# A change to a kernel

A Trainium2 kernel in Tile for eight cores. Each change is traced through the code before it is run; then its result is given, and at the end why.

## The inputs

From the reference program:

~~~python
kernel_name = 'mk_sandwich_d1_jaxref_r8_f4ca7e'
~~~

The reference program's inputs, by name, type and shape, before any split over the cores:

~~~text
L0_attn_x: bfloat16 [8, 512, 128]
L0_attn_w_q: bfloat16 [16, 64, 128]
L0_attn_w_k: bfloat16 [16, 64, 128]
L0_attn_w_v: bfloat16 [16, 64, 128]
L0_attn_w_o: bfloat16 [1024, 128]
L0_ffn_wqkv: bfloat16 [2, 128, 1536]
L0_ffn_q_scale: bfloat16 [2, 64]
L0_ffn_k_scale: bfloat16 [2, 64]
L0_ffn_wo: bfloat16 [2, 512, 128]
L0_ffn_ln_g: bfloat16 [2, 128]
L0_ffn_ln_b: bfloat16 [2, 128]
L0_ffn_w1: bfloat16 [2, 128, 682]
L0_ffn_b1: bfloat16 [2, 682]
L0_ffn_w2: bfloat16 [2, 341, 128]
L0_ffn_b2: bfloat16 [2, 128]
~~~

## The kernel

This version passes the check below. Lines that stand in the diff are not repeated here, as marked.

~~~python
import math
import numpy as np
import ml_dtypes
import concourse.bass as bass
from concourse import mybir
BF = mybir.dt.bfloat16
F32 = mybir.dt.float32
AF = mybir.ActivationFunctionType
OP = mybir.AluOpType
AX = mybir.AxisListType
T = 512
HID = 341
SET_E = "natural_log_exp_and_others"
SET_G = "gelu_and_others"
def input_shard_spec():
    return {"L0_attn_x": (("core_a", "core_b", "hbm"), None, None)}
def _const_mats():
    eye = np.eye(128, dtype=np.float64)
    cen = eye - 1.0 / 128
    cl = cen.copy()
    cl[64:] = 0
    cu = cen.copy()
    cu[:64] = 0
    ones = np.full((128, 128), 1.0 / 128)
    brow = np.zeros((128, 128))
    brow[0] = 1
    brow[32] = 1
    blk = np.zeros((128, 2))
    blk[:64, 0] = 1
    blk[64:, 1] = 1
    key = np.arange(128)[:, None]
    q = np.arange(64)[None, :]
# ... lines 33 to 42 stand in the diff
    half = np.arange(0, dh, 2, dtype=np.float32)
    inv = (1.0 / 10000.0 ** (half / dh)).astype(np.float32)
    t = np.arange(T, dtype=np.float32)
    fr = t[:, None] * inv[None, :]
    fr = np.concatenate([fr, fr], axis=-1).astype(np.float64)
    base = ((half + 0.4 * dh) / (1.4 * dh)).astype(np.float64)
    power = (t.astype(np.float64) - T // 2) / 32.0
    sc = base[None, :] ** power[:, None]
    sc = np.concatenate([sc, sc], axis=-1)
    sgn = np.where(np.arange(dh) < 32, -1.0, 1.0)
    a = np.stack([np.cos(fr) * sc, np.cos(fr) / sc], axis=1)
    b = np.stack([np.sin(fr) * sc * sgn, np.sin(fr) / sc * sgn], axis=1)
    a = a.reshape(4, 128, 2, 64).transpose(1, 0, 2, 3).reshape(128, 512)
    b = b.reshape(4, 128, 2, 64).transpose(1, 0, 2, 3).reshape(128, 512)
    return np.concatenate([a, b], axis=1).astype(np.float32)
def kernel(tc, ins, outs):
    nc = tc.nc
    PS = bass.MemoryType.PSUM
    x = ins["L0_attn_x"]
    out = outs[0]
    ca, cb = _const_mats()
    ca_d = nc.inline_tensor(ca, name="const_a")
    cb_d = nc.inline_tensor(cb, name="const_b")
    rope_d = nc.inline_tensor(_rope_tables(), name="const_rope")
# ... lines 67 to 77 stand in the diff
            ld = nc.scalar.preload_act_table_set(table)
            for i in phase["insts"]:
                tc.add_manual_dep(ld.ins, i.ins.name, nosync, reason="table order")
            phase["load"], phase["insts"] = ld, []
        def act(o, i, f, **kw):
            r = nc.scalar.activation(o, i, f, **kw)
            if phase["load"] is not None:
                tc.add_manual_dep(r.ins, phase["load"].ins.name, nosync, reason="table order")
            phase["insts"].append(r)
            return r
        def M(name="psm"):
            return psM.tile([128, 512], F32, name=name, tag="M")
        xT = cst.tile([128, T], BF, name="xT")
        wT = [cst.tile([128, 1024], BF, name=f"w{i}T") for i in range(3)]
        cat = cst.tile([128, ca_d.shape[1]], BF, name="cat")
        cbt = cst.tile([128, cb_d.shape[1]], BF, name="cbt")
        rope = cst.tile([128, 2, 4, 2, 64], F32, name="rope")
        nc.scalar.dma_start(out=cat[:], in_=ca_d[:, :])
        nc.sync.dma_start_transpose(out=xT[:].unsqueeze(1), in_=x[0])
        for wt, nm in zip(wT, ("L0_attn_w_q", "L0_attn_w_k", "L0_attn_w_v")):
            nc.sync.dma_start_transpose(out=wt[:].unsqueeze(1), in_=ins[nm][:, :, :].flatten_outer_dims())
        new_phase(SET_E)
        eye = cat[:, 0:128]
        cen = cat[:, 128:256]
        ones = cat[:, 256:384]
        blk = cat[:, 384:386]
# ... lines 104 to 118 stand in the diff
        b1z = cst.tile([128, 2, 6, 128], BF, name="b1z")
        V1 = cst.tile([128, 4, 16, 65], BF, name="V1")
# ... lines 121 to 173 stand in the diff
        xn = cst.tile([128, T], BF, name="xn")
        QT = cst.tile([128, 8, T], BF, name="QT")
        KT = cst.tile([128, 8, T], BF, name="KT")
        OT = cst.tile([128, 8, T], BF, name="OT")
# ... lines 178 to 183 stand in the diff
            dps = M("xps")
# ... lines 185 to 257 stand in the diff
                    for j in range(2):
                        for par in range(2):
                            hl = 2 * j + par
                            nc.tensor.matmul(
                                O[:, hl * 65:hl * 65 + 65],
                                lhsT=P[:, par, bi, j, :],
                                rhs=V1[:, kb, 4 * qd + hl, :],
# ... lines 265 to 293 stand in the diff
                o = 32 * hf
                s2 = qk_s[:, l, :, 32 - o:64 - o].unsqueeze(1).to_broadcast([128, 4, 2, 32])
                nc.gpsimd.tensor_tensor(tabB[:, l, :, :, o:o + 32], rope[:, 1, :, :, o:o + 32], s2, OP.mult)
        def prep_ffn(l):
            if l == 0:
                nc.vector.tensor_copy(vecf[:], vecs[:])
            for ag in range(2):
                dst = w1g[:, l, 3 * ag:3 * ag + 3].rearrange("p a b -> p (a b)")[:, 0:HID]
                nc.gpsimd.tensor_scalar(dst, w1[:, l, ag * HID:(ag + 1) * HID], vecf[:, 0, l:l + 1], None, OP.mult)
                bps = M("b1ps")
                nc.tensor.matmul(bps[0:1, 0:HID], lhsT=vecs[:, 1, l:l + 1], rhs=w1[:, l, ag * HID:(ag + 1) * HID], start=True, stop=True)
                full = wk.tile([1, HID], F32, name="b1full")
                nc.vector.tensor_tensor(full[:], bps[0:1, 0:HID], b1r[:, l, ag * HID:(ag + 1) * HID], OP.add)
# ... lines 307 to 320 stand in the diff
            ap = M("aps")
            for p in range(8):
                nc.tensor.matmul(ap[:, :n], lhsT=wo1c[:, p, :], rhs=OT[:, p, cs], start=(p == 0), stop=(p == 7))
            rs = ln_rs(ap[:, :n], n)
# ... lines 325 to 421 stand in the diff
                p = M("gp")
                for ci in range(3):
                    s = slice(ci * 128, (ci + 1) * 128)
                    nc.tensor.matmul(p[:, s], lhsT=b1z[:, l, 3 * ag + ci], rhs=brow, start=True, stop=False)
                    nc.tensor.matmul(p[:, s], lhsT=w1g[:, l, 3 * ag + ci], rhs=hn[:], start=False, stop=True)
# ... lines 427 to 494 stand in the diff
~~~

## The check

Each version is built for the chip and then run in the instruction-level simulator with its race detector on. The run must end, and the outputs must be finite and agree with the reference within bounds. A version can fail by a data race, a semaphore race, a deadlock, NaN or inf, wrong values, a read of memory that it has not written, or a refusal by the build. The simulator fills memory that was never written with NaN and refuses most reads of bytes that still belong to an earlier tile. Tile gives a tile its slot at its first write; tiles of one tag take their slots in the order in which the code first writes them, while other ready work may be reordered; a deadlock over slots is found when the kernel is built. The race detector takes semaphore waits and drains, with what follows from them, as order. Queue order serves between TensorE's matmuls and transposes, except in the row-tile case below; on another engine it does not order a compute instruction's write after an earlier compute instruction's read, whatever the distance. It also counts as data races, when nothing orders them, two engines on one PSUM bank and 32-partition quadrant, reads included; two matmuls from different row tiles of one tiling mode into one bank and quadrant; and two Pool instructions in which different Q7 cores both read or both write the same 16 partitions, the cores being counted from each operand's start partition. A wait on an engine's compute instruction covers its earlier compute instructions. Most reads of SBUF or PSUM bytes last written under another tensor's name are refused, padding included.

## Change 1, to the kernel above

~~~diff
--- before.py
+++ after.py
@@ -33,10 +33,14 @@
     ok = (key - q >= 0) & (key - q <= 64)
     m = np.where(ok, 0.0, -1e30)
     m_first = np.where(ok & (key >= 64), 0.0, -1e30)
-    std = np.concatenate([m, m] * 2, axis=1)
-    first = np.concatenate([m_first, m] * 2, axis=1)
+    std = np.concatenate([m, m] * 4, axis=1)
+    first = np.concatenate([m_first, m] * 4, axis=1)
+    el = eye.copy()
+    el[64:] = 0
+    eu = eye.copy()
+    eu[:64] = 0
     a = np.concatenate([eye, cen, ones, blk], axis=1)
-    b = np.concatenate([cl, cu, brow, std, first], axis=1)
+    b = np.concatenate([cl, cu, brow, std, first, el, eu], axis=1)
     return a.astype(ml_dtypes.bfloat16), b.astype(ml_dtypes.bfloat16)
 def _rope_tables():
     dh = 64
@@ -67,11 +71,9 @@
     nosync = mybir.DependencyInfo(mybir.DependencyClass.NoSync, mybir.DependencyReason.DATA)
     with (
         tc.tile_pool(name="cst", bufs=1) as cst,
-        tc.tile_pool(name="wk", bufs=3) as wk,
+        tc.tile_pool(name="wk", bufs=4) as wk,
         tc.tile_pool(name="pp", bufs=6) as pp,
-        tc.tile_pool(name="psS", bufs=2, space=PS) as psS,
-        tc.tile_pool(name="psO", bufs=1, space=PS) as psO,
-        tc.tile_pool(name="psM", bufs=3, space=PS) as psM,
+        tc.tile_pool(name="psM", bufs=8, space=PS) as psM,
     ):
         phase = {"load": None, "insts": []}
         def new_phase(table):
@@ -104,15 +106,16 @@
         cen_l = cbt[:, 0:128]
         cen_u = cbt[:, 128:256]
         brow = cbt[:, 256:384]
-        m_std = cbt[:, 384:640]
-        m_first = cbt[:, 640:896]
+        m_std = cbt[:, 384:896]
+        m_first = cbt[:, 896:1408]
+        eye_l = cbt[:, 1408:1536]
+        eye_u = cbt[:, 1536:1664]
         wqkv = cst.tile([128, 2, 1536], BF, name="wqkv")
         qk_s = cst.tile([128, 2, 2, 64], BF, name="qk_s")
         wo1 = cst.tile([128, 8, 128], BF, name="wo1")
-        woz = cst.tile([128, 2, 2, 4, 128], BF, name="woz")
+        wo = cst.tile([128, 2, 4, 128], BF, name="wo")
         w1 = cst.tile([128, 2, 2 * HID], BF, name="w1")
-        w2z = cst.tile([128, 2, 2, 3, 128], BF, name="w2z")
-        w2f = cst.tile([128, 3, 128], BF, name="w2f")
+        w2 = cst.tile([128, 2, 3, 128], BF, name="w2")
         b1r = cst.tile([1, 2, 2 * HID], BF, name="b1r")
         vecs = cst.tile([128, 3, 2], BF, name="vecs")
         w1g = cst.tile([128, 2, 6, 128], BF, name="w1g")
@@ -121,53 +124,42 @@
         VO = cst.tile([128, 2, 4, 8, 65], BF, name="VO")
         VE = cst.tile([128, 2, 4, 8, 65], BF, name="VE")
         QK = cst.tile([128, 2, 8, 64 + T], BF, name="QK")
-        OTL = cst.tile([128, 2, 4, T + 2], BF, name="OTL")
-        UT = cst.tile([128, 2, 3, T + 2], BF, name="UT")
-        XS0 = cst.tile([128, T + 1], BF, name="XS0")
+        OTL = cst.tile([128, 2, 4, T], BF, name="OTL")
+        UT = cst.tile([128, 2, 3, T], BF, name="UT")
+        XS = [cst.tile([128, T + 1], BF, name=f"XS{i}") for i in range(4)]
         eps = cst.tile([128, 1], F32, name="eps")
         lnb = cst.tile([128, 1], F32, name="lnb")
         nc.vector.memset(eps[:], 1e-5)
         nc.vector.memset(lnb[:], 0.5 * 17 * math.log(2.0))
         nc.gpsimd.memset(V1[:, :, :, 64:65], 1.0)
-        nc.gpsimd.memset(woz[:, :, 0, :, 64:128], 0.0)
-        nc.gpsimd.memset(woz[:, :, 1, :, 0:64], 0.0)
-        nc.gpsimd.memset(w2z[:], 0.0)
-        nc.gpsimd.memset(w2f[:, 2], 0.0)
-        nc.vector.memset(XS0[:], 0.0)
+        nc.gpsimd.memset(w2[64:128, :, 2], 0.0)
+        for t_ in XS:
+            nc.vector.memset(t_[64:128, 0:1], 0.0)
         nc.vector.memset(b1z[:], 0.0)
-        nc.vector.memset(w1g[:], 0.0)
+        nc.vector.memset(w1g[:, :, 2:6:3, 85:128], 0.0)
         sp = nc.sync.dma_start
+        sp(out=wo1[:], in_=ins["L0_attn_w_o"][:, :].rearrange("(k p) d -> p k d", p=128))
         sp(out=wqkv[:, 0], in_=ins["L0_ffn_wqkv"][0])
-        sp(out=wo1[:], in_=ins["L0_attn_w_o"][:, :].rearrange("(k p) d -> p k d", p=128))
         sp(out=cbt[:], in_=cb_d[:, :])
         sp(out=rope[:].rearrange("p a b c d -> p (a b c d)"), in_=rope_d[:, :])
         for i, nm in enumerate(("L0_ffn_q_scale", "L0_ffn_k_scale")):
             sp(out=qk_s[:, :, i, :], in_=ins[nm][:, :].partition_broadcast(128))
-        with nc.allow_non_contiguous_dma(reason="small vectors and half rows"):
+        with nc.allow_non_contiguous_dma(reason="small vectors"):
+            sp(out=wo[:], in_=ins["L0_ffn_wo"][:, :, :].rearrange("l (k p) d -> p l k d", p=128))
+            for i, nm in enumerate(("L0_ffn_ln_g", "L0_ffn_ln_b", "L0_ffn_b2")):
+                sp(out=vecs[:, i, :], in_=ins[nm][:, :].rearrange("l p -> p l"), allow_slow_non_contiguous=True)
+            sp(out=w1[:], in_=ins["L0_ffn_w1"][:, :, :].rearrange("l c n -> c l n"))
+            sp(out=b1r[:], in_=ins["L0_ffn_b1"][:, :].unsqueeze(0))
             for l in range(2):
-                if l == 1:
-                    sp(out=wqkv[:, 1], in_=ins["L0_ffn_wqkv"][1])
-                for h in range(2):
-                    c = slice(64 * h, 64 * h + 64)
-                    sp(out=woz[:, l, h, :, c], in_=ins["L0_ffn_wo"][l].rearrange("(k p) d -> p k d", p=128)[:, :, c])
-                if l == 0:
-                    for i, nm in enumerate(("L0_ffn_ln_g", "L0_ffn_ln_b", "L0_ffn_b2")):
-                        sp(out=vecs[:, i, :], in_=ins[nm][:, :].rearrange("l p -> p l"), allow_slow_non_contiguous=True)
-                    sp(out=w1[:], in_=ins["L0_ffn_w1"][:, :, :].rearrange("l c n -> c l n"))
-                    sp(out=b1r[:], in_=ins["L0_ffn_b1"][:, :].unsqueeze(0))
-                    for h in range(2):
-                        c = slice(64 * h, 64 * h + 64)
-                        sp(out=w2z[:, l, h, 0:2, c], in_=ins["L0_ffn_w2"][l][0:256].rearrange("(k p) d -> p k d", p=128)[:, :, c])
-                        sp(out=w2z[:85, l, h, 2, c], in_=ins["L0_ffn_w2"][l][256:341][:, c])
-                else:
-                    sp(out=w2f[:, 0:2], in_=ins["L0_ffn_w2"][l][0:256].rearrange("(k p) d -> p k d", p=128))
-                    sp(out=w2f[:85, 2], in_=ins["L0_ffn_w2"][l][256:341])
+                sp(out=w2[:, l, 0:2], in_=ins["L0_ffn_w2"][l][0:256].rearrange("(k p) d -> p k d", p=128))
+            sp(out=w2[:85, :, 2], in_=ins["L0_ffn_w2"][:, 256:341].rearrange("l p d -> p l d"))
+            sp(out=wqkv[:, 1], in_=ins["L0_ffn_wqkv"][1])
         def ln_rs(dps, n):
             sq = wk.tile([128, 256], BF, name="lnsq")
             nc.scalar.activation(sq[:, :n], dps, AF.Square)
             vps = M("varps")
             nc.tensor.matmul(vps[:, :n], lhsT=ones, rhs=sq[:, :n], start=True, stop=True)
-            rs = wk.tile([128, 256], F32, name="lnrs", bufs=4)
+            rs = wk.tile([128, 256], F32, name="lnrs")
             act(rs[:, :n], vps[:, :n], AF.Ln, bias=eps[:])
             act(rs[:, :n], rs[:, :n], AF.Exp, scale=-0.5)
             return rs
@@ -178,6 +170,16 @@
         RL = cst.tile([128, 16 + 16, 4], F32, name="RL")
         x1 = cst.tile([128, T], BF, name="x1")
         x1n = cst.tile([128, 4, 128], BF, name="x1n")
+        vecf = cst.tile([128, 3, 2], F32, name="vecf")
+        wo1c = cst.tile([128, 8, 128], BF, name="wo1c")
+        wsum = cst.tile([128, 8], F32, name="wsum")
+        tabA = cst.tile([128, 2, 4, 2, 64], BF, name="tabA")
+        tabB = cst.tile([128, 2, 4, 2, 64], BF, name="tabB")
+        w2c = cst.tile([128, 3, 128], BF, name="w2c")
+        w2s = cst.tile([128, 3], F32, name="w2s")
+        mine = cst.tile([128, 4, 128], BF, name="mine")
+        every = [cst.tile([128, 8, 256], BF, name=f"every{h}") for h in range(2)]
+        st = {"proj": [0, 0], "att": [0] * 4, "step": [0] * 4, "prep": 0}
         def project(h):
             c0 = 256 * h
             cs = slice(c0, c0 + 256)
@@ -185,73 +187,77 @@
             nc.tensor.matmul(dps[:, :256], lhsT=cen, rhs=xT[:, cs], start=True, stop=True)
             rs = ln_rs(dps[:, :256], 256)
             nc.vector.tensor_tensor(xn[:, cs], dps[:, :256], rs[:, :256], OP.mult)
-            k = 0
-            def qk(qd):
-                nonlocal k
+            yield
+            k = h
+            for qd in range(4):
                 for dst, w in ((QT, wT[0]), (KT, wT[1])):
                     ps = M("qkps")
                     p3 = ps[:].rearrange("p (a t) -> p a t", a=2)
                     for i in range(2):
                         p = 2 * qd + i
                         nc.tensor.matmul(p3[:, i, :], lhsT=w[:, p * 128:(p + 1) * 128], rhs=xn[:, cs], start=True, stop=True)
+                    k += 1
                     if k % 2 == 0 and h == 0:
                         nc.scalar.activation(dst[:, 2 * qd:2 * qd + 2, cs], p3, AF.Copy)
                     else:
                         nc.vector.tensor_copy(dst[:, 2 * qd:2 * qd + 2, cs], p3)
-                    k += 1
-            def v(c, i):
-                nonlocal k
-                ps = M("vps")
-                nc.tensor.matmul(ps[:], lhsT=xn[:, c * 128:(c + 1) * 128], rhs=wT[2][:, i * 512:(i + 1) * 512], start=True, stop=True)
-                src = ps[:].rearrange("p (b d) -> p b d", d=64)
-                if k % 2 == 0 and h == 0:
-                    nc.scalar.activation(V1[:, c, 8 * i:8 * i + 8, 0:64], src, AF.Copy)
-                else:
-                    nc.vector.tensor_copy(V1[:, c, 8 * i:8 * i + 8, 0:64], src)
-                k += 1
-            for qd in range(4):
-                qk(qd)
-                v(2 * h + qd % 2, qd // 2)
-        def norm_O(O, idx):
+                if qd % 2 == 0:
+                    i = qd // 2
+                    for c in (2 * h, 2 * h + 1):
+                        ps = M("vps")
+                        nc.tensor.matmul(ps[:], lhsT=xn[:, c * 128:(c + 1) * 128], rhs=wT[2][:, i * 512:(i + 1) * 512], start=True, stop=True)
+                        src = ps[:].rearrange("p (b d) -> p b d", d=64)
+                        if c == 0:
+                            nc.scalar.activation(V1[:, c, 8 * i:8 * i + 8, 0:64], src, AF.Copy)
+                        else:
+                            nc.vector.tensor_copy(V1[:, c, 8 * i:8 * i + 8, 0:64], src)
+                st["proj"][h] = qd + 1
+                yield
+        def norm_O(O, idx, on):
             o3 = O[:, 0:260].rearrange("p (b d) -> p b d", d=65)
             rl = RL[:, idx, :]
             nc.vector.reciprocal(rl.unsqueeze(2), o3[:, :, 64:65])
-            on = wk.tile([128, 256], BF, name="on", bufs=4)
             nc.vector.tensor_tensor(
-                on[:].rearrange("p (b d) -> p b d", d=64), o3[:, :, 0:64],
+                on.rearrange("p (b d) -> p b d", d=64), o3[:, :, 0:64],
                 rl.unsqueeze(2).to_broadcast([128, 4, 64]), OP.mult,
             )
-            tp = psM.tile([128, 2, 128], BF, name="otps", tag="M")
-            for i in range(2):
+        def transposed(on, n):
+            tp = psM.tile([128, n, 128], BF, name="otps", tag="M")
+            for i in range(n):
                 nc.tensor.transpose(tp[:, i, :], on[:, i * 128:(i + 1) * 128], eye)
             return tp
-        def attn1(c):
-            cs = slice(c * 128, (c + 1) * 128)
-            for qd in range(4):
+        quads = [(c, qd) for c in range(4) for qd in range(4)]
+        def attn_lane():
+            while quads:
+                c, qd = quads.pop(0)
+                while st["proj"][0] <= qd or (c >= 2 and st["proj"][1] <= qd):
+                    yield
+                cs = slice(c * 128, (c + 1) * 128)
                 blocks = list(range(c, -1, -1))
                 groups = [blocks[i:i + 2] for i in range(0, len(blocks), 2)]
                 Ps = []
                 for g in groups:
-                    S = psS.tile([128, 2, 512], F32, name="S", tag="S")
+                    S = [M("Se"), M("So")]
                     n = len(g)
                     for bi, kb in enumerate(g):
                         for j in range(2):
                             for par in range(2):
                                 r0 = par * 64
                                 nc.tensor.matmul(
-                                    S[:, par, (bi * 2 + j) * 128:(bi * 2 + j + 1) * 128],
+                                    S[par][:, (bi * 2 + j) * 128:(bi * 2 + j + 1) * 128],
                                     lhsT=KT[r0:r0 + 64, 2 * qd + j, kb * 128:(kb + 1) * 128],
                                     rhs=QT[r0:r0 + 64, 2 * qd + j, cs],
                                     start=True, stop=True,
                                 )
                     P = pp.tile([128, 2, 2, 2, 128], BF, name="P")
-                    act(P[:, :, 0:n].rearrange("p a b j q -> p a (b j q)"), S[:, :, 0:n * 256], AF.Exp, scale=0.125)
-                    if g[0] == c:
-                        for par in range(2):
+                    for par in range(2):
+                        act(P[:, par, 0:n].rearrange("p b j q -> p (b j q)"), S[par][:, 0:n * 256], AF.Exp, scale=0.125)
+                        if g[0] == c:
                             pv = P[:, par, 0]
                             nc.gpsimd.affine_select(pv, pv, pattern=[[0, 2], [1, 128]], compare_op=OP.is_ge, fill=0.0, base=0, channel_multiplier=-1)
                     Ps.append((g, P))
-                O = psO.tile([128, 512], F32, name="O", tag="O")
+                    yield
+                O = M("O")
                 order = [(kb, bi, P) for g, P in Ps for bi, kb in enumerate(g)]
                 order = order[1:] + order[:1]
                 for ki, (kb, bi, P) in enumerate(order):
@@ -265,29 +271,13 @@
                                 start=(ki == 0 and hl == 0), stop=(ki == len(order) - 1),
                                 skip_group_check=True,
                             )
-                tp = norm_O(O, 4 * c + qd)
+                on = wk.tile([128, 256], BF, name="on")
+                norm_O(O, 4 * c + qd, on[:])
+                yield
+                tp = transposed(on, 2)
                 nc.vector.tensor_copy(OT[:, 2 * qd:2 * qd + 2, cs], tp[:])
-        project(0)
-        attn1(0)
-        attn1(1)
-        project(1)
-        vecf = cst.tile([128, 3, 2], F32, name="vecf")
-        wo1c = cst.tile([128, 8, 128], BF, name="wo1c")
-        wsum = cst.tile([128, 8], F32, name="wsum")
-        tabA = cst.tile([128, 2, 4, 2, 64], BF, name="tabA")
-        tabB = cst.tile([128, 2, 4, 2, 64], BF, name="tabB")
-        w2c = cst.tile([128, 3, 128], BF, name="w2c")
-        w2s = cst.tile([128, 3], F32, name="w2s")
-        def prep0():
-            nc.vector.tensor_reduce(wsum[:], wo1[:], AX.X, OP.add)
-            nc.vector.tensor_scalar(wsum[:], wsum[:], 1.0 / 128, None, OP.mult)
-            nc.vector.tensor_tensor(wo1c[:], wo1[:], wsum[:].unsqueeze(2).to_broadcast([128, 8, 128]), OP.subtract)
-            nc.gpsimd.memset(VO[:, :, :, :, 64:65], 1.0)
-            nc.gpsimd.memset(VE[0:64, :, 0], 0.0)
-            nc.gpsimd.memset(QK[:, :, :, 0:64], 0.0)
-            for t_ in (OTL, UT):
-                nc.gpsimd.memset(t_[:, :, :, 0:1], 0.0)
-                nc.gpsimd.memset(t_[:, :, :, T + 1:T + 2], 0.0)
+                st["att"][c] += 1
+                yield
         def prep_tab(l):
             nc.gpsimd.tensor_tensor(tabA[:, l], rope[:, 0], qk_s[:, l].unsqueeze(1).to_broadcast([128, 4, 2, 64]), OP.mult)
             for hf in range(2):
@@ -307,14 +297,44 @@
                 bz = b1z[:, l, 3 * ag:3 * ag + 3].rearrange("p a b -> p (a b)")
                 nc.vector.tensor_copy(bz[0:1, 0:HID], full[:])
                 nc.vector.tensor_tensor(bz[32:33, 0:HID], full[:], bz[0:1, 0:HID], OP.subtract)
-        def prep_w2c():
-            nc.vector.tensor_reduce(w2s[:], w2f[:], AX.X, OP.add)
+                yield
+        def prep():
+            while st["proj"][1] < 1:
+                yield
+            nc.gpsimd.memset(VO[:, :, :, :, 64:65], 1.0)
+            nc.gpsimd.memset(VE[0:64, :, 0], 0.0)
+            nc.gpsimd.memset(QK[:, :, :, 0:64], 0.0)
+            nc.vector.tensor_reduce(wsum[:], wo1[:], AX.X, OP.add)
+            nc.vector.tensor_scalar(wsum[:], wsum[:], 1.0 / 128, None, OP.mult)
+            yield
+            nc.gpsimd.tensor_tensor(wo1c[:], wo1[:], wsum[:].unsqueeze(2).to_broadcast([128, 8, 128]), OP.subtract)
+            prep_tab(0)
+            while st["att"][2] < 2:
+                yield
+            yield from prep_ffn(0)
+            st["prep"] = 1
+            yield from prep_ffn(1)
+            prep_tab(1)
+            st["prep"] = 2
+            nc.vector.tensor_reduce(w2s[:], w2[:, 1], AX.X, OP.add)
             nc.vector.tensor_scalar(w2s[:], w2s[:], 1.0 / 128, None, OP.mult)
-            nc.vector.tensor_tensor(w2c[:], w2f[:], w2s[:].unsqueeze(2).to_broadcast([128, 3, 128]), OP.subtract)
-        prep0()
-        prep_tab(0)
-        attn1(2)
-        attn1(3)
+            yield
+            nc.gpsimd.tensor_tensor(w2c[:], w2[:, 1], w2s[:].unsqueeze(2).to_broadcast([128, 3, 128]), OP.subtract)
+            yield
+            for u in range(4):
+                while st["step"][u] < 4:
+                    yield
+                x1p = psM.tile([128, 128], BF, name="x1p", tag="M")
+                h, j = divmod(u, 2)
+                while st["step"][2 * h + 1] < 4:
+                    yield
+                nc.tensor.transpose(x1p[:], x1[:, 256 * h + j:256 * h + 256:2], eye)
+                nc.vector.tensor_copy(x1n[:, u], x1p[:])
+                yield
+        def skew(dst, u, f):
+            for hp in range(2):
+                r = slice(64 * hp, 64 * hp + 64)
+                f(dst[r, u * 128 + hp:u * 128 + hp + 128], r)
         def resid1(u):
             cs = slice(u * 128, (u + 1) * 128)
             n = 128
@@ -325,97 +345,113 @@
             t1 = wk.tile([128, 128], BF, name="t1")
             nc.vector.tensor_tensor(t1[:], ap[:, :n], rs[:, :n], OP.mult)
             nc.vector.tensor_tensor(x1[:, cs], t1[:], xT[:, cs], OP.add)
+            yield
             dps = M("dps")
             nc.tensor.matmul(dps[:, :n], lhsT=cen, rhs=x1[:, cs], start=True, stop=True)
             rs = ln_rs(dps[:, :n], n)
-            for hp in range(2):
-                r = slice(64 * hp, 64 * hp + 64)
-                nc.vector.tensor_tensor(XS0[r, u * 128 + hp:u * 128 + hp + n], dps[r, :n], rs[r, :n], OP.mult)
-        def local_attn(l, u, XS, XA):
-            cs = slice(u * 128, (u + 1) * 128)
+            skew(XS[0], u, lambda o, r: nc.vector.tensor_tensor(o, dps[r, :n], rs[r, :n], OP.mult))
+            yield
+        def local_attn(l, u, X, XA):
+            c0 = u * 128
+            cs = slice(c0, c0 + 128)
+            SQ = wk.tile([128, 8, 128], BF, name="SQ")
+            for i in range(2):
+                sqp = M("sqp")
+                for b in range(4):
+                    col = i * 512 + b * 128
+                    nc.tensor.matmul(sqp[:, b * 128:(b + 1) * 128], lhsT=wqkv[:, l, col:col + 128], rhs=X[:, cs], start=True, stop=True)
+                nc.scalar.activation(SQ[:, 4 * i:4 * i + 4].rearrange("p a t -> p (a t)"), sqp[:], AF.Square)
+            yield
             vp = M("vp")
-            nc.tensor.matmul(vp[:], lhsT=XS[:, cs], rhs=wqkv[:, l, 1024:1536], start=True, stop=True)
+            nc.tensor.matmul(vp[:], lhsT=X[:, cs], rhs=wqkv[:, l, 1024:1536], start=True, stop=True)
+            ssp = M("ssp")
+            for b in range(8):
+                nc.tensor.matmul(ssp[:, 2 * b:2 * b + 2], lhsT=SQ[:, b, :], rhs=blk, start=True, stop=True)
+            rn = wk.tile([128, 16], F32, name="rn")
+            nc.vector.tensor_scalar(rn[:], ssp[:, 0:16], 1e-24, None, OP.max)
+            act(rn[:], rn[:], AF.Ln, scale=float(2 ** 17))
+            act(rn[:], rn[:], AF.Exp, scale=-0.5, bias=lnb[:])
             nc.scalar.activation(VO[:, l, u, :, 0:64], vp[:].rearrange("p (h d) -> p h d", d=64), AF.Copy)
             nc.sync.dma_start(out=VE[64:128, l, u], in_=VO[0:64, l, u])
             if u < 3:
                 nc.sync.dma_start(out=VE[0:64, l, u + 1], in_=VO[64:128, l, u])
-            for hh in range(2):
-                sqp = M("sqp")
-                for b in range(4):
-                    col = (b // 2) * 512 + (2 * hh + b % 2) * 128
-                    nc.tensor.matmul(sqp[:, b * 128:(b + 1) * 128], lhsT=wqkv[:, l, col:col + 128], rhs=XS[:, cs], start=True, stop=True)
-                SQ = wk.tile([128, 4, 128], BF, name="SQ")
-                nc.scalar.activation(SQ[:].rearrange("p a t -> p (a t)"), sqp[:], AF.Square)
+            yield
+            ms = []
+            for i in range(2):
                 qp = M("qp")
-                for i in range(2):
-                    nc.tensor.matmul(qp[:, i * 256:(i + 1) * 256], lhsT=XS[:, cs], rhs=wqkv[:, l, i * 512 + hh * 256:i * 512 + hh * 256 + 256], start=True, stop=True)
-                for b in range(4):
-                    nc.tensor.matmul(sqp[:, 2 * b:2 * b + 2], lhsT=SQ[:, b, :], rhs=blk, start=True, stop=True)
-                rn = wk.tile([128, 8], F32, name="rn", bufs=4)
-                nc.vector.tensor_scalar(rn[:], sqp[:, 0:8], 1e-24, None, OP.max)
-                act(rn[:], rn[:], AF.Ln, scale=float(2 ** 17))
-                act(rn[:], rn[:], AF.Exp, scale=-0.5, bias=lnb[:])
+                nc.tensor.matmul(qp[:], lhsT=X[:, cs], rhs=wqkv[:, l, i * 512:(i + 1) * 512], start=True, stop=True)
                 qn = wk.tile([128, 8, 64], BF, name="qn")
-                nc.vector.tensor_tensor(qn[:], qp[:].rearrange("p (a d) -> p a d", d=64), rn[:].unsqueeze(2).to_broadcast([128, 8, 64]), OP.mult)
-                q4 = qn[:].rearrange("p (a h) d -> p a h d", a=2)
-                m1 = wk.tile([128, 2, 4, 64], BF, name="m1")
-                m2 = wk.tile([128, 2, 4, 64], BF, name="m2")
-                nc.vector.tensor_tensor(m1[:], q4, tabA[:, l, u].unsqueeze(2).to_broadcast([128, 2, 4, 64]), OP.mult)
+                nc.vector.tensor_tensor(qn[:], qp[:].rearrange("p (a d) -> p a d", d=64), rn[:, 8 * i:8 * i + 8].unsqueeze(2).to_broadcast([128, 8, 64]), OP.mult)
+                m1 = wk.tile([128, 8, 64], BF, name="m1")
+                m2 = wk.tile([128, 8, 64], BF, name="m2")
+                nc.vector.tensor_tensor(m1[:], qn[:], tabA[:, l, u, i].unsqueeze(1).to_broadcast([128, 8, 64]), OP.mult)
                 for hf in range(2):
                     o = 32 * hf
-                    nc.vector.tensor_tensor(m2[:, :, :, o:o + 32], q4[:, :, :, 32 - o:64 - o], tabB[:, l, u, :, o:o + 32].unsqueeze(2).to_broadcast([128, 2, 4, 32]), OP.mult)
+                    nc.vector.tensor_tensor(m2[:, :, o:o + 32], qn[:, :, 32 - o:64 - o], tabB[:, l, u, i, o:o + 32].unsqueeze(1).to_broadcast([128, 8, 32]), OP.mult)
+                ms.append((m1, m2))
+                if i == 0:
+                    yield
+            yield
+            for i in range(2):
                 tp = M("tp")
-                m1f = m1[:].rearrange("p a h d -> p (a h d)")
-                m2f = m2[:].rearrange("p a h d -> p (a h d)")
+                m1f = ms[i][0][:].rearrange("p h d -> p (h d)")
+                m2f = ms[i][1][:].rearrange("p h d -> p (h d)")
                 for b in range(4):
                     s = slice(b * 128, (b + 1) * 128)
                     nc.tensor.matmul(tp[:, s], lhsT=m1f[:, s], rhs=eye, start=True, stop=False)
                     nc.tensor.matmul(tp[:, s], lhsT=m2f[:, s], rhs=eye, start=False, stop=True)
-                nc.scalar.activation(QK[:, l, 4 * hh:4 * hh + 4, 64 + u * 128:64 + (u + 1) * 128], tp[:].rearrange("p (b t) -> p b t", b=4), AF.Copy)
-                S = psS.tile([128, 2, 512], F32, name="SL", tag="S")
-                for par in range(2):
-                    nc.tensor.matmul(S[:, par, 0:256], lhsT=eye, rhs=(m_first if u == 0 else m_std), start=True, stop=False, skip_group_check=True)
-                for j in range(2):
-                    for w in range(2):
-                        for par in range(2):
-                            r0 = par * 64
-                            q0 = u * 128 + w * 64
-                            nc.tensor.matmul(
-                                S[:, par, (j * 2 + w) * 64:(j * 2 + w + 1) * 64],
-                                lhsT=QK[r0:r0 + 64, l, 4 * hh + 2 + j, q0:q0 + 128],
-                                rhs=QK[r0:r0 + 64, l, 4 * hh + j, 64 + q0:128 + q0],
-                                start=False, stop=True, skip_group_check=True,
-                            )
-                P = pp.tile([128, 2, 2, 2, 64], BF, name="PL", bufs=4)
-                act(P[:].rearrange("p a j w q -> p a (j w q)"), S[:, :, 0:256], AF.Exp, scale=8.0)
-                O = psO.tile([128, 512], F32, name="OL", tag="O")
+                nc.scalar.activation(QK[:, l, 4 * i:4 * i + 4, 64 + c0:64 + c0 + 128], tp[:].rearrange("p (b t) -> p b t", b=4), AF.Copy)
+            yield
+            P = pp.tile([128, 2, 4, 2, 64], BF, name="PL")
+            S = [M("Se"), M("So")]
+            for par in range(2):
+                nc.tensor.matmul(S[par][:], lhsT=eye, rhs=(m_first if u == 0 else m_std), start=True, stop=False, skip_group_check=True)
+            for j in range(4):
+                for w in range(2):
+                    for par in range(2):
+                        r0 = par * 64
+                        q0 = c0 + w * 64
+                        nc.tensor.matmul(
+                            S[par][:, (j * 2 + w) * 64:(j * 2 + w + 1) * 64],
+                            lhsT=QK[r0:r0 + 64, l, 4 + j, q0:q0 + 128],
+                            rhs=QK[r0:r0 + 64, l, j, 64 + q0:128 + q0],
+                            start=False, stop=True, skip_group_check=True,
+                        )
+            for par in range(2):
+                act(P[:, par].rearrange("p j w q -> p (j w q)"), S[par][:], AF.Exp, scale=8.0)
+            yield
+            on = wk.tile([128, 512], BF, name="onl")
+            for hh in range(2):
+                O = M("OL")
                 for w in (1, 0):
                     for j in range(2):
                         for par in range(2):
                             hl = 2 * j + par
                             nc.tensor.matmul(
                                 O[w * 64:(w + 1) * 64, hl * 65:hl * 65 + 65],
-                                lhsT=P[:, par, j, w, :],
+                                lhsT=P[:, par, 2 * hh + j, w, :],
                                 rhs=(VO if w else VE)[:, l, u, 4 * hh + hl, :],
                                 start=(hl == 0), stop=True, skip_group_check=True,
                             )
-                t4 = norm_O(O, 16 + 8 * l + 2 * u + hh)
-                nc.vector.tensor_copy(OTL[:, l, 2 * hh:2 * hh + 2, 1 + u * 128:1 + (u + 1) * 128], t4[:])
-            c0, n = u * 128, 128 + (u == 3)
+                norm_O(O, 16 + 8 * l + 2 * u + hh, on[:, hh * 256:(hh + 1) * 256])
+            yield
+            t4 = transposed(on, 4)
+            nc.vector.tensor_copy(OTL[:, l, :, cs], t4[:])
+            yield
             yp = M("yp")
-            nc.tensor.matmul(yp[:, :n], lhsT=eye, rhs=XS[:, c0:c0 + n], start=True, stop=False)
+            n = 128
+            nc.tensor.matmul(yp[:, :n], lhsT=eye_l, rhs=X[:, cs], start=True, stop=False)
+            nc.tensor.matmul(yp[:, :n], lhsT=eye_u, rhs=X[:, c0 + 1:c0 + 129], start=False, stop=False)
             for p in range(4):
-                for hp in range(2):
-                    nc.tensor.matmul(yp[:, :n], lhsT=woz[:, l, hp, p, :], rhs=OTL[:, l, p, 1 - hp + c0:1 - hp + c0 + n], start=False, stop=(p == 3 and hp == 1))
-            nc.vector.tensor_copy(XA[:, c0:c0 + n], yp[:, :n])
-        def ffn_norm(l, u, XA):
+                nc.tensor.matmul(yp[:, :n], lhsT=wo[:, l, p, :], rhs=OTL[:, l, p, cs], start=False, stop=(p == 3))
+            skew(XA, u, lambda o, r: nc.vector.tensor_copy(o, yp[r, :n]))
+            yield
+        def ffn_norm(l, u, XA, hn):
             cs = slice(u * 128, (u + 1) * 128)
             dps = M("fps")
             nc.tensor.matmul(dps[:, :128], lhsT=cen, rhs=XA[:, cs], start=True, stop=True)
             rs = ln_rs(dps[:, :128], 128)
-            hn = wk.tile([128, 128], BF, name="hn", bufs=4)
             nc.vector.tensor_tensor(hn[:], dps[:, :128], rs[:, :128], OP.mult)
-            return hn
         def ffn_gate(l, u, hn):
             ps = []
             for ag in (1, 0):
@@ -427,68 +463,100 @@
                 ps.append(p)
             g = wk.tile([128, 384], BF, name="g")
             act(g[:], ps[0][:, 0:384], AF.Gelu)
-            nc.vector.tensor_tensor(UT[:, l, :, 1 + u * 128:1 + (u + 1) * 128], ps[1][:, 0:384].rearrange("p (a t) -> p a t", a=3), g[:].rearrange("p (a t) -> p a t", a=3), OP.mult)
+            nc.vector.tensor_tensor(UT[:, l, :, u * 128:(u + 1) * 128], ps[1][:, 0:384].rearrange("p (a t) -> p a t", a=3), g[:].rearrange("p (a t) -> p a t", a=3), OP.mult)
         def ffn_out(u, XA, XN):
-            c0, n = u * 128, 128 + (u == 3)
+            c0, n = u * 128, 128
+            cs = slice(c0, c0 + 128)
             yp = M("y2")
-            nc.tensor.matmul(yp[:, :n], lhsT=eye, rhs=XA[:, c0:c0 + n], start=True, stop=False)
+            nc.tensor.matmul(yp[:, :n], lhsT=eye_l, rhs=XA[:, cs], start=True, stop=False)
+            nc.tensor.matmul(yp[:, :n], lhsT=eye_u, rhs=XA[:, c0 + 1:c0 + 129], start=False, stop=False)
             for ci in range(3):
-                for hp in range(2):
-                    nc.tensor.matmul(yp[:, :n], lhsT=w2z[:, 0, hp, ci, :], rhs=UT[:, 0, ci, 1 - hp + c0:1 - hp + c0 + n], start=False, stop=(ci == 2 and hp == 1))
-            nc.vector.tensor_scalar(XN[:, c0:c0 + n], yp[:, :n], vecf[:, 2, 0:1], None, OP.add)
-            if u == 0:
-                nc.vector.memset(XN[64:128, 0:1], 0.0)
-        XA0 = cst.tile([128, T + 1], BF, name="XA0")
-        XN0 = cst.tile([128, T + 1], BF, name="XN0")
-        XA1 = cst.tile([128, T + 1], BF, name="XA1")
+                nc.tensor.matmul(yp[:, :n], lhsT=w2[:, 0, ci, :], rhs=UT[:, 0, ci, cs], start=False, stop=(ci == 2))
+            skew(XN, u, lambda o, r: nc.vector.tensor_scalar(o, yp[r, :n], vecf[r, 2, 0:1], None, OP.add))
         XB = cst.tile([128, T + 1], BF, name="XB")
-        for u in range(4):
-            resid1(u)
-            local_attn(0, u, XS0, XA0)
-        prep_ffn(0)
-        prep_ffn(1)
-        prep_tab(1)
-        prep_w2c()
-        hns = [ffn_norm(0, u, XA0) for u in range(4)]
-        for u in range(4):
-            x1p = psM.tile([128, 128], BF, name="x1p", tag="M")
-            nc.tensor.transpose(x1p[:], x1[:, u * 128:(u + 1) * 128], eye)
-            nc.vector.tensor_copy(x1n[:, u], x1p[:])
-        new_phase(SET_G)
-        for u in range(4):
-            ffn_gate(0, u, hns[u])
-            ffn_out(u, XA0, XN0)
-        new_phase(SET_E)
-        hns = []
-        for u in range(4):
-            local_attn(1, u, XN0, XA1)
-            hns.append(ffn_norm(1, u, XA1))
-            c0, n = u * 128, 128 + (u == 3)
-            nc.gpsimd.tensor_scalar(XB[:, c0:c0 + n], XA1[:, c0:c0 + n], vecf[:, 2, 1:2], None, OP.add)
-        new_phase(SET_G)
-        for u in range(4):
-            ffn_gate(1, u, hns[u])
-        new_phase(SET_E)
-        mine = cst.tile([128, 4, 128], BF, name="mine")
-        every = cst.tile([128, 8, 512], BF, name="every")
-        for u in range(4):
+        hns = {}
+        def gates(l, h):
+            new_phase(SET_G)
+            for u in (2 * h, 2 * h + 1):
+                ffn_gate(l, u, hns[l, u])
+            if (l, h) != (1, 1):
+                new_phase(SET_E)
+        def final(h):
             fp = M("fp")
-            c0 = u * 128
-            nc.tensor.matmul(fp[:, :128], lhsT=XB[:, c0:c0 + 128], rhs=cen_l, start=True, stop=False)
-            nc.tensor.matmul(fp[:, :128], lhsT=XB[:, c0 + 1:c0 + 129], rhs=cen_u, start=False, stop=False)
-            for ci in range(3):
-                nc.tensor.matmul(fp[:, :128], lhsT=UT[:, 1, ci, 1 + c0:129 + c0], rhs=w2c[:, ci, :], start=False, stop=(ci == 2))
-            scr = wk.tile([128, 128], BF, name="scr")
-            var = wk.tile([128, 1], F32, name="fvar", bufs=4)
-            nc.scalar.activation(scr[:], fp[:, :128], AF.Square, accum_out=var[:])
-            act(var[:], var[:], AF.Ln, scale=1.0 / 128, bias=eps[:])
-            act(var[:], var[:], AF.Exp, scale=-0.5)
-            nc.vector.scalar_tensor_tensor(mine[:, u, :], fp[:, :128], var[:], x1n[:, u, :], OP.mult, OP.add)
-        with tc.collective(replica_groups=[list(range(8))], shared_outs=[every[:]], sems=1) as cc:
-            (recv,) = cc.sems
-            cc.remote_dma_broadcast_einops(every[:], mine[:].rearrange("p j d -> p (j d)"), remote_sem=recv, repeat="R p f -> S p R f")
-            cc.wait_inc(recv, 16, acquire=[every[:]])
-        e4 = every[:].rearrange("p r (u d) -> p r u d", u=4)
-        o4 = out[:, :, :].rearrange("r (u p) d -> p r u d", p=128)
-        for r in range(8):
-            (nc.sync if r % 2 else nc.scalar).dma_start(out=o4[:, r], in_=e4[:, r])
+            b0 = 256 * h
+            var = wk.tile([128, 2], F32, name="fvar")
+            for j in range(2):
+                s = slice(j * 128, (j + 1) * 128)
+                nc.tensor.matmul(fp[:, s], lhsT=XB[:, b0 + j:b0 + 256:2], rhs=cen_l, start=True, stop=False)
+                nc.tensor.matmul(fp[:, s], lhsT=XB[:, b0 + 1 + j:b0 + 257:2], rhs=cen_u, start=False, stop=False)
+                for ci in range(3):
+                    nc.tensor.matmul(fp[:, s], lhsT=UT[:, 1, ci, b0 + j:b0 + 256:2], rhs=w2c[:, ci, :], start=False, stop=(ci == 2))
+                scr = wk.tile([128, 128], BF, name="scr")
+                nc.scalar.activation(scr[:], fp[:, s], AF.Square, accum_out=var[:, j:j + 1])
+            nc.gpsimd.tensor_scalar(var[:], var[:], 1.0 / 128, 1e-5, OP.mult, OP.add)
+            nc.gpsimd.tensor_scalar(var[:], var[:], -0.5, None, OP.pow)
+            for j in range(2):
+                s = slice(j * 128, (j + 1) * 128)
+                nc.vector.scalar_tensor_tensor(mine[:, 2 * h + j, :], fp[:, s], var[:, j:j + 1], x1n[:, 2 * h + j, :], OP.mult, OP.add)
+        def tile_lane(u):
+            while st["att"][u] < 4:
+                yield
+            yield from resid1(u)
+            for l in range(2):
+                X, XA = XS[2 * l], XS[2 * l + 1]
+                yield from local_attn(l, u, X, XA)
+                while st["prep"] < l + 1:
+                    yield
+                hn = wk.tile([128, 128], BF, name="hn", bufs=8)
+                hns[l, u] = hn
+                ffn_norm(l, u, XA, hn)
+                if l == 1:
+                    skew(XB, u, lambda o, r: nc.gpsimd.tensor_scalar(o, XA[r, u * 128 + r.start // 64:u * 128 + r.start // 64 + 128], vecf[r, 2, 1:2], None, OP.add))
+                ready.add((l, u))
+                yield
+                while (l, u // 2) not in gated:
+                    yield True
+                if l == 0:
+                    ffn_out(u, XA, XS[2])
+                yield
+        ready, gated = set(), set()
+        def gate_lane():
+            for l, h in ((0, 0), (0, 1), (1, 0), (1, 1)):
+                while not {(l, 2 * h), (l, 2 * h + 1)} <= ready:
+                    yield
+                gates(l, h)
+                gated.add((l, h))
+                yield
+        def run(lanes):
+            live = list(lanes)
+            rounds = 0
+            while live:
+                rounds += 1
+                assert rounds < 2000, st
+                for g in list(live):
+                    try:
+                        next(g)
+                    except StopIteration:
+                        live.remove(g)
+        def counted(u):
+            g = tile_lane(u)
+            while True:
+                if u and st["step"][u - 1] <= st["step"][u]:
+                    yield
+                    continue
+                before = st["att"][u]
+                try:
+                    r = next(g)
+                except StopIteration:
+                    st["step"][u] = 10 ** 6
+                    return
+                if before == 4 and not r:
+                    st["step"][u] += 1
+                yield
+        run([project(0), attn_lane(), attn_lane(), project(1), counted(0), counted(1), counted(2), counted(3), gate_lane(), prep()])
+        with tc.collective(replica_groups=[list(range(8))], shared_outs=[e[:] for e in every], sems=2) as cc:
+            for h in range(2):
+                final(h)
+                cc.remote_dma_broadcast_einops(every[h][:], mine[:, 2 * h:2 * h + 2].rearrange("p j d -> p (j d)"), remote_sem=cc.sems[h], repeat="R p f -> S p R f")
+                cc.wait_inc(cc.sems[h], 16, acquire=[every[h][:]])
+                nc.sync.dma_start(out=out[:, 256 * h:256 * h + 256, :].rearrange("r (p j) d -> p r (j d)", j=2), in_=every[h][:])
~~~

### Trace

**1. The diff in order, no judgement.**
- Constants: masks become 512 wide; `el`, `eu` join `cbt`, now 1664 columns.
- Pools: `wk` bufs 4; `psS`, `psO` go; `psM` has 8 slots.
- Weights: `woz`, `w2z`, `w2f` become `wo`, `w2`.
- State: `OTL`, `UT` lose their side columns; `XS0`, `XA0`, `XN0`, `XA1` become `XS[0..3]`, each `[128, 513]`.
- Memsets: the full `XS0` memset shrinks to `t_[64:128, 0:1]`; `w1g` shrinks to 85:128 of blocks 2 and 5; `woz`, `w2z`, `w2f` and side columns go.
- Loads: reordered and merged.
- `project`, `attn_lane`, `prep`, `local_attn`: generators; score tiles become two `M` tiles.
- `skew`: shifted half-tile writes into `XS` and `XB`; for `yp`, `X` and `XA` are read back through `eye_l`, `eye_u`.
- Gates, `final`: two halves; `pow` on Pool; `XB` read with step 2; two broadcasts, two semaphores.
- `run`, `counted`: fix the trace order.

**2. Constants.** `cl 128, cu 128, brow 128, std 512, first 512, el 128, eu 128` end at 128, 256, 384, 896, 1408, 1536, 1664. The slices `384:896`, `896:1408`, `1408:1536`, `1536:1664` match.

**3. Space.** PSUM has 8 slots of one 2 KiB bank, exactly 16 KiB.

For SBUF per partition, the `cst` tiles up to `XS` come to about 93.9 KB: `QK` 18432, `V1`, `VO`, `VE` 8320 each, `wqkv` and the `wT` tiles 6144 each, and the rest. `xn`, `QT`, `KT`, `OT`, `RL`, `x1`, `x1n`, `wo1c`, both tables, `w2c`, `mine`, `every` and `XB` bring this to 139230 bytes.

`wk`: `lnsq` 2048, `lnrs` 4096, `on` 2048, `b1full` 5456, `t1` 1024, `SQ` 8192, `rn` 256, `qn` 4096, `m1`+`m2` 8192, `onl` 4096, `hn` 2048, `g` 3072, `scr` 1024, in all 45648. `pp` holds `P` and `PL` at 6 × 2048 each, 24576. The sum is 209454; small tiles and 32-byte padding add about 600, giving about 210050. The Trainium skill's SBUF page gives about 208 KiB usable, 212992. It fits by under 3 KiB.

**4. Can the slots deadlock?** Each `M` tile is written and last read inside one generator step; no step holds more than two before a reader frees them (`Se`/`So`, `vp`/`ssp`, the two `gp`). The open case is `m1`/`m2`: each lane writes two before its `tp` step, with 4 slots. If lanes 0 and 1 hold four, lane 2's `m1` waits for `tp` of lane 0, which stands later in the code. That `tp` reads only `ms` of its own lane, already in slots, and needs an `M` slot; the earlier `qp` tiles free theirs once `qn` is written, and `qn` has slots left. Thus `tp` can run ahead. `SQ`, `rn` and `onl` are one per lane, four in all. `hn` has 8 slots for 8 tiles. No cycle is seen.

**5. Does the lane runner end?** `if u and st["step"][u - 1] <= st["step"][u]` holds lane u back. Waits on `prep` count as steps, waits on a gate (`yield True`) do not. Lane u reaches the `prep` wait no earlier than lane u-1, so it needs no more steps and is never held for good. `prep` needs only `proj`, `att`, and, in its tail, `step` of the tile lanes. The trace finishes.

**6. Banks and row tiles.** Even and odd heads use partitions 0 and 64 as row tiles and write `S[0]` and `S[1]`, separate tiles and therefore separate banks. In `OL` the halves write `O[w * 64:...]`, different quadrants, each beginning with `hl == 0` as its start. This matches the PSUM page: the first matmul clears the bits for its quadrants only. Closed.

**7. Smaller weight memsets.** `w2` block 2 is zeroed on 64:128, then `sp(out=w2[:85, :, 2]...)` fills 0:85, so 85:128 stays zero. `w1g` is written for 341 = 256 + 85 columns per group and zeroed from 85 on in blocks 2 and 5. Every byte read has a writer.

**8. Who writes every byte of `XS`?** `skew` calls `f(dst[r, u * 128 + hp:u * 128 + hp + 128], r)`.
- Partitions 0:64 (`hp=0`): u=0 writes 0..127, u=1 128..255, u=3 384..511.
- Partitions 64:128 (`hp=1`): u=0 writes 1..128, u=3 385..512. The memset writes column 0.

So partitions 0:64 of column 512 have no writer in any of the four tiles. The old code zeroed all of `XS0`, and wrote 129 columns over all partitions for u=3 in `XA0`, `XN0`, `XA1`. Is column 512 read there?

**9. The read.** `rhs=X[:, c0 + 1:c0 + 129]` with u=3 has c0 = 384: columns 385..512, all 128 partitions. `eye_u` has zero rows 0..63, so those values should not count. The matmul nevertheless multiplies them: a product of zero and NaN is NaN. Output column 127 of `yp` sums over all 128 input rows, so, unless the read itself is refused, all its output partitions become NaN, and `skew(XA, u, ...)` copies them into `XA`. `ffn_out` does the same with `XA[:, c0 + 1:c0 + 129]`.

**10. Is it only the last tile?** For u=0 the read covers column 128 on partitions 0:64, whose writer is lane 1's `skew`. Whether that stands earlier depends on when `att[1]` reaches 4; the u=3 case needs no such order.

**11. `XB` likewise.** It has no memset. Partitions 64:128 of column 0 are read by `XB[:, b0 + j:b0 + 256:2]` at h=0, j=0 against zero rows of `cen_l`. Partitions 0:64 of column 512 are read by `XB[:, b0 + 1 + j:b0 + 257:2]` at h=1, j=1 (258 to 512) against zero rows of `cen_u`. Both are unwritten and are read by the matmuls into `fp`.

**12. Rest, briefly.** Each broadcast has its own semaphore and its own `every[h]`, awaited at 16. The Pool `pow` works on SBUF `var`. The strided output pairs tokens 2p+j, matching the `x1` transposes with step 2.

**13. Weighing.** The build should go through. The certain fault is the unwritten cells beside the skewed tiles, multiplied by zero weights. `cst` has one slot per tile and these bytes had no earlier owner, so they hold the simulator's NaN fill, not an earlier tile's data. The forecast is NaN in `yp`, first at the `eye_u` matmul; reporting it as an unwritten read is the second possibility.

Verdict before the run: it produces NaN or inf (chance of passing: 4 in 100).

### Result

The version was refused by the build.

~~~text
AssertionError: tensor_scalar on nc.gpsimd: op0=pow and op1=bypass must each be one of bypass, add, subtract, mult, max, min, is_equal, is_gt, is_ge, is_le, is_lt, the Pool engine's TENSOR_SCALAR op set (neuron-cc: NCC_IXCG966 "Instruction engine check failed (Pool)"; a bit-vector op pair is a Vector-engine-only form there, NCC_IBIR766). not_equal and the bit-vector ops run on nc.vector.tensor_scalar; divide, pow, mod and abs_max on neither engine's tensor_scalar
~~~

## Trying a fix

The message refuses `op0=pow` with `op1=bypass` on `nc.gpsimd`, and says `pow` is allowed on neither engine's `tensor_scalar`. Change 1's line in `final`, `nc.gpsimd.tensor_scalar(var[:], var[:], -0.5, None, OP.pow)`, is the only such call; step 12 passed it. Moving it to VectorE would be refused as well. The repair must supply (sum/128 + 1e-5)^(-0.5): the `Ln` and `Exp` pair through `act`, as before the change. After `gates(1, 1)` the Gelu set stays loaded, because `(l, h) != (1, 1)` skips the reload, so that reload returns too. Behind the refusal, steps 8, 9 and 11 hold in this: cells beside the skewed tiles reach matmuls unwritten, and a zero weight does not excuse that. Zeroing `XS` and `XB` whole also covers the boundary columns of step 10.

~~~diff
--- before.py
+++ after.py
@@ -135,5 +135,5 @@
         nc.gpsimd.memset(w2[64:128, :, 2], 0.0)
         for t_ in XS:
-            nc.vector.memset(t_[64:128, 0:1], 0.0)
+            nc.vector.memset(t_[:], 0.0)
         nc.vector.memset(b1z[:], 0.0)
         nc.vector.memset(w1g[:, :, 2:6:3, 85:128], 0.0)
@@ -475,4 +475,5 @@
             skew(XN, u, lambda o, r: nc.vector.tensor_scalar(o, yp[r, :n], vecf[r, 2, 0:1], None, OP.add))
         XB = cst.tile([128, T + 1], BF, name="XB")
+        nc.vector.memset(XB[:], 0.0)
         hns = {}
         def gates(l, h):
@@ -480,6 +481,5 @@
             for u in (2 * h, 2 * h + 1):
                 ffn_gate(l, u, hns[l, u])
-            if (l, h) != (1, 1):
-                new_phase(SET_E)
+            new_phase(SET_E)
         def final(h):
             fp = M("fp")
@@ -494,6 +494,6 @@
                 scr = wk.tile([128, 128], BF, name="scr")
                 nc.scalar.activation(scr[:], fp[:, s], AF.Square, accum_out=var[:, j:j + 1])
-            nc.gpsimd.tensor_scalar(var[:], var[:], 1.0 / 128, 1e-5, OP.mult, OP.add)
-            nc.gpsimd.tensor_scalar(var[:], var[:], -0.5, None, OP.pow)
+            act(var[:], var[:], AF.Ln, scale=1.0 / 128, bias=eps[:])
+            act(var[:], var[:], AF.Exp, scale=-0.5)
             for j in range(2):
                 s = slice(j * 128, (j + 1) * 128)
~~~

No `pow` remains, the last `Ln` and `Exp` follow a load of their own set, and every cell of `XS` and `XB` holds a finite value before its first read. No tile is added, so the space total stays near 210050 of about 212,800 bytes. The refusal came in `final`, after `run`, so slot allocation, the space total and the races are still untested. The `m1` and `m2` slots and the two broadcasts are the main risks; passing is somewhat likelier than not. Chance of passing: 60 in 100.

The patched version was refused by the build.

~~~text
ValueError: Not enough space for pool "pp" with 24 kb per partition, max_allocated=0 in MemoryType.SB. There was 19.71875 kb per partition left
Pool allocated at kernel.py:75
~~~

### A second try, on top of the first

The run shows the `pow` refusal gone; a fault it hid now shows. Pool `pp` wants 24 kb per partition and 19.71875 kb is left, 4.28125 kb short. Change 1 dropped `bufs=4` from `PL` and doubled the tile: `P` and `PL` each take 6 × 2048 bytes. It also raised `wk` to four buffers, so `b1full` takes four of about 1.3 kb. Step 3 counted on 208 KiB; the room here is smaller. A repair can free slots that no lane needs. Each of four tile lanes holds one `PL`, read in its next step, so four suffice, which frees 4 kb. `b1full` is read within its own step, so two suffice, freeing about 2.7 kb. `P` keeps six, of which two attention lanes hold at most four.

~~~diff
--- before.py
+++ after.py
@@ -293,5 +293,5 @@
                 bps = M("b1ps")
                 nc.tensor.matmul(bps[0:1, 0:HID], lhsT=vecs[:, 1, l:l + 1], rhs=w1[:, l, ag * HID:(ag + 1) * HID], start=True, stop=True)
-                full = wk.tile([1, HID], F32, name="b1full")
+                full = wk.tile([1, HID], F32, name="b1full", bufs=2)
                 nc.vector.tensor_tensor(full[:], bps[0:1, 0:HID], b1r[:, l, ag * HID:(ag + 1) * HID], OP.add)
                 bz = b1z[:, l, 3 * ag:3 * ag + 3].rearrange("p a b -> p (a b)")
@@ -403,5 +403,5 @@
                 nc.scalar.activation(QK[:, l, 4 * i:4 * i + 4, 64 + c0:64 + c0 + 128], tp[:].rearrange("p (b t) -> p b t", b=4), AF.Copy)
             yield
-            P = pp.tile([128, 2, 4, 2, 64], BF, name="PL")
+            P = pp.tile([128, 2, 4, 2, 64], BF, name="PL", bufs=4)
             S = [M("Se"), M("So")]
             for par in range(2):
~~~

`pp` now needs 12 + 8 = 20 kb, and the room grows to about 22.4 kb, so the pools fit. The fifth `PL` is first written after the code of the first lane's reads, so its slot comes free without a cycle. Scheduling, slots of `m1` and `m2`, races and values are reached only now; the eight-slot `M` tag and the compute between the two broadcasts are the chief remaining risks. Chance of passing: 60 in 100.

The patched version passed the check.

The run confirms that the build accepts the `Ln` and `Exp` pair and that the pools fit; the patched version was not run on a chip. It cures the refusal and gives up the root on Pool and some slots. The zeroing had no run alone. "The room here is smaller" and "near 210050" are false: the printed shapes total about 217200, and the room left agrees with 208 KiB within 160 bytes. Fewer `P` slots could also save space.

## Why change 1 failed

The message of the first run gives the rule: an operation must be in the set allowed for that instruction on that engine, wherever its operands lie. Before the change, ScalarE took this root with `Ln` and `Exp` activations, after a last `new_phase(SET_E)`.

The second run showed a fault of space: the pools must fit together in the usable bytes of a partition, about 208 KiB by the Trainium skill's SBUF page. Before the change, `PL` was half as large with four slots, and `wk` had three buffers.

Zeroing `XS` and `XB` removes a further fault, which no run reached: an unwritten value takes part in a matmul even when its weight is zero.

On a chip. The build refuses this version, so no program exists and nothing reaches a chip.

The trace in hindsight. Step 12 went wrong: "The Pool `pow` works on SBUF `var`." Only the memory was checked; that the operation is legal in Pool's `tensor_scalar` was assumed. Step 13 built on it with "The build should go through." The printed line shows the engine, the instruction and `OP.pow`, an operation new to this place. The allowed set itself appears only in the message.

Step 3 is false as well, and the second run bears that out. The printed shapes give 146398 bytes for the `cst` tiles that it sums to 139230, so 7168 bytes were left out. With its own figures for `wk`, `pp`, small tiles and padding the total is about 217200, some 4.2 KB above the 212992 that it takes as the limit. The limit was right within 160 bytes and the sum was wrong, so step 13's "The build should go through" was false on this count too. The patched version frees 6848 bytes, which by the same count brings the total to about 210400.

Steps 8, 9 and 11 name another fault, unwritten cells of `XS` and `XB` multiplied by zero rows. It is plain in the code, but no run showed it, since the build refused first.

To carry over. When a change gives an instruction a new operation or moves it to another engine, check that operation against the set allowed for that instruction on that engine, apart from checking the operands' memory. When a space total comes within a few KB of the limit, recount every tile from its shape before relying on it.
